# Conditional stream mixing, routed low-rank experts and paged attention with residual

A Trainium2 kernel in raw Bass, and a series of changes to it. Each change is traced through the code, then its result is given.

The 64 sequences are handled as 16 groups of four, 128 rows to a group, in stages named `prologue`, `mixing`, `splitting`, `projections` and `attention`. Each printed stage runs one program on each engine that it uses, and counting semaphores order the engines against each other as well as dependent instructions on one engine. In `projections` the Pool engine fills the pair `ra`, while the Vector engine rotates each block through the single buffer `rb` and writes the scaled result to the pair `rn`. In `attention` the routine `groups` walks the groups with buffers chosen by parity: the Pool engine gathers value rows through `idx`, the tensor engine scores and weighs, and the Vector engine adds a mask built from `iota` and takes the maximum.

## The inputs

The reference program's inputs, by name, type and shape:

~~~text
x: float32 [64, 32, 512]
itok_B_0_15: int32 [64]
itok_B_0_7: int32 [64]
itok_Bx16_0_63: int32 [64, 16]
itok_B_207_1644: int32 [64]
L0_cond_weights: float32 [16, 32, 32]
L1_cond_W: float32 [512, 512]
L1_cond_Wr: float32 [8, 512]
L1_cond_A: float32 [8, 16, 512]
L1_cond_B: float32 [8, 512, 16]
L2_cond_weights: float32 [16, 32, 32]
L3_cond_Wq: float32 [4096, 512]
L3_cond_Wk: float32 [1024, 512]
L3_cond_Wv: float32 [1024, 512]
L3_cond_Wo: float32 [512, 4096]
L3_cond_q_norm_w: float32 [128]
L3_cond_k_norm_w: float32 [128]
L3_cond_k_cache: float32 [64, 32, 8, 128]
L3_cond_v_cache: float32 [64, 32, 8, 128]
~~~

## The kernel

This version passes the check below. Parts that the changes do not touch are left out, as marked.

~~~python
from contextlib import ExitStack
import concourse.bass as bass
from concourse import mybir
from concourse.alu_op_type import AluOpType as ALU
F32, F16, BF16 = mybir.dt.float32, mybir.dt.float16, mybir.dt.bfloat16
I32, U32 = mybir.dt.int32, mybir.dt.uint32
ACT = mybir.ActivationFunctionType
AX = mybir.AxisListType
SP = mybir.EngineType.SP
RMAX = bass.bass_isa.ReduceOp.max
ds = bass.ds
P = 128
B, S, D = 64, 32, 512
BT = P // S
NT = B // BT
KD = D // P
SETS, MIX = 16, 32
E, R = 8, 16
ER = E * R
ROUTE = E + ER
HD, HQ, HK = 128, 32, 8
REP = HQ // HK
PAGES, PS, NPP = 64, 32, 16
L = PS * NPP
LK = L + S
LC = L // P
NQ, NKV = HQ * HD, HK * HD
NW = NQ + 2 * NKV
QB, KB, VB = NQ // D, NKV // D, NKV // D
ROT = QB + KB
BLK = ROT + VB
HB = D // HD
HALF = HD // 2
HALVES = ROT * HB
PG = HK * 2 * PS
EPS = 1e-6
SCALE = float(HD) ** -0.5
TOP = 2.0 ** 14
TINY = 2.0 ** -16
EXPONENT = 0x7F800000
MASKED = -1e30
LANG_BIAS, LORA = 5.0, 32.0 / 16.0
ROUND = 1.5 * 2.0 ** 23
TWO_PI = (6.28125, 0.0019350051879882812, 3.019916050561733e-07)
CH = 4096
SC = 1024
def after(eng, sem, value):
    if not isinstance(value, int) or value > 0:
        eng.wait_ge(sem, value)
def hold(eng, sem, value, passed):
    eng.wait_ge(sem, value)
    eng.sem_inc(passed, 1)
def conditional_residual(nc, x, cond_r, lang_r, len_r, lens, pages, pages_r, mix0, mix2, lin_t, router_t, a_t,
                         b_t, wq_t, wk_t, wv_t, wo_t, q_norm, k_norm, k_t, v_rows, inv_freq, out):
    x_v = x.rearrange("(t b) s d -> t (b s) d", b=BT)
    out_v = out.rearrange("(t b) s d -> t (b s) d", b=BT)
    x3_d = nc.dram_tensor("x3_scratch", (NT, P, D), F32).ap()
    k_d = nc.dram_tensor("k_parts", (PAGES, P, PG), F16).ap()
    v_d = nc.dram_tensor("v_parts", (PAGES * PS, HK * 2 * HD), F16).ap()
    wo_d = nc.dram_tensor("wo_parts", (P, HQ, 2, D), F16).ap()
    kn_d = nc.dram_tensor("k_new_parts", (B, P, PG), F16).ap()
    vn_d = nc.dram_tensor("v_new_parts", (B, P, NKV), BF16).ap()
    q_d = nc.dram_tensor("q_parts", (NT, QB, P, BT, 2 * HB * S), F16).ap()
    whole = ExitStack()
    with whole:
        def keep(name, shape, dt):
            return whole.enter_context(nc.sbuf_tensor(name, shape, dt))
# ... lines 68 to 80 left out
        with ab:
            def mid(name, shape, dt):
                return ab.enter_context(nc.sbuf_tensor(name, shape, dt))
# ... lines 84 to 88 left out
            with ExitStack() as mix:
                mt = lambda name, shape, dt: mix.enter_context(nc.sbuf_tensor(name, shape, dt))
# ... lines 91 to 104 left out
def prologue(nc, parts, cos, sin, wa, wb, blocks, g0, g2, bias, iota8, cond_r, lang_r, len_r, lens, pages,
# ... lines 106 to 114 left out
    with ctx:
        def sb(name, shape, dt):
            return ctx.enter_context(nc.sbuf_tensor("pro_" + name, shape, dt))
        def sem(name):
            return ctx.enter_context(nc.semaphore("pro_" + name))
        NBUF = 4
# ... lines 121 to 147 left out
        N_IN = 4 * 4 + 1 + 1 + 2 + 1
        @block.sync
        def _(sp):
            for r in range(BT):
                rows = slice(r * S, (r + 1) * S)
                for dst, src in ((cond_i, cond_r), (lang_i, lang_r), (len_i, len_r), (pages_i, pages_r)):
                    sp.dma_start(dst[rows, :], src[r:r + 1, :].to_broadcast([S, src.shape[1]])).then_inc(inputs, 16)
            sp.dma_start(lens_i[:, :], lens.rearrange("(o b) -> o b", o=1).to_broadcast([P, B])).then_inc(inputs, 16)
            sp.dma_start(page_row[:, :], pages.rearrange("(o b) j -> o (b j)", o=1)).then_inc(inputs, 16)
            for i, w in enumerate((q_norm, k_norm)):
                sp.dma_start(norms[:, i, :], w.rearrange("(o d) -> o d", o=1).to_broadcast([P, HD])).then_inc(inputs, 16)
            sp.dma_start(freq[:, :], inv_freq.rearrange("(o d) -> o d", o=1).to_broadcast([P, HALF])).then_inc(inputs, 16)
            for i, (_, src) in enumerate(sources):
                after(sp, scanned, i - NBUF + 1)
                dst = ring[:, i % NBUF, :]
                if len(src.shape) == 3:
                    dst = dst.rearrange("p (n m) -> p n m", m=src.shape[2])
                sp.dma_start(dst, src).then_inc(loaded[i % NBUF], 16)
        @block.gpsimd
        def _(pool):
            n = 0
            def step(ins):
                nonlocal n
                n += 1
                ins.then_inc(pool_chain, 1)
                pool.wait_ge(pool_chain, n)
            step(nc.gpsimd.memset(ident[:, :], 0.0))
            step(nc.gpsimd.affine_select(out=ident[:, :], in_=ident[:, :], compare_op=ALU.not_equal, fill=1.0,
# ... lines 176 to 185 left out
            nc.gpsimd.tensor_copy(row_f[:, :], row_i[:, :]).then_inc(made, 1)
            pool.wait_ge(ready, 1)
            for t in range(NT):
                for dst, src in ((g0, mix0), (g2, mix2)):
                    nc.gpsimd.indirect_dma_start(out=dst[:, t, :], out_offset=None, in_=src,
                                                 in_offset=bass.IndirectOffsetOnAxis(mix_idx[:, t:t + 1], 0)
                                                 ).then_inc(gathered, 16)
            pool.wait_ge(local, 1)
            nc.gpsimd.partition_all_reduce(mag[:, 0:4], pow2[:, 0:4], P, RMAX).then_inc(reduced, 1)
            pool.wait_ge(gathered, 2 * NT * 16)
        @block.vector
        def _(dve):
            n = 0
            def step(ins):
                nonlocal n
                n += 1
                ins.then_inc(chain, 1)
                dve.wait_ge(chain, n)
            v = nc.vector
            dve.wait_ge(inputs, N_IN * 16)
# ... lines 206 to 244 left out
            for i in range(len(sources)):
                dve.wait_ge(loaded[i % NBUF], 16 * (i // NBUF + 1))
                v.tensor_reduce(found[:, i:i + 1], ring[:, i % NBUF, :], AX.X, ALU.max,
                                apply_absolute_value=True).then_inc(scanned, 1)
            dve.wait_ge(scanned, len(sources))
            for col in range(4):
# ... lines 251 to 255 left out
            step(v.tensor_scalar(out=up[:, 0:1], in0=up[:, 0:1], scalar1=16.0, scalar2=None, op0=ALU.mult))
            v.tensor_tensor(pow2[:, 0:1], pow2[:, 0:1], up[:, 0:1], ALU.max).then_inc(local, 1)
            dve.wait_ge(reduced, 1)
            step(v.tensor_scalar(out=mag[:, :], in0=mag[:, :], scalar1=TINY, scalar2=None, op0=ALU.max))
# ... lines 260 to 276 left out
        def _(act):
            act.wait_ge(trig, 1)
            nc.scalar.activation(sin[:, :, :], angle[:, :, :], ACT.Sin)
            nc.scalar.activation(cos[:, :, :], fold[:, :, :], ACT.Sin).then_inc(tables, 1)
            act.wait_ge(tables, 1)
def mixing(nc, ident, blocks, g0, g2, bias, iota8, x_v, lin_t, router_t, a_t, b_t, x3_d):
    TI = 4
    ctx = ExitStack()
    with ctx:
        def sb(name, shape, dt):
            return ctx.enter_context(nc.sbuf_tensor("mix_" + name, shape, dt))
        def sem(name):
            return ctx.enter_context(nc.semaphore("mix_" + name))
# ... lines 290 to 298 left out
        x1t = [sb(f"x1t{j}", [P, D], F32) for j in range(TI)]
        logit = [sb(f"logit{j}", [P, E], F32) for j in range(TI)]
        top = [sb(f"top{j}", [P, 8], F32) for j in range(TI)]
        top_i = [sb(f"top_i{j}", [P, 8], U32) for j in range(TI)]
        top_f = [sb(f"top_f{j}", [P, 8], F32) for j in range(TI)]
        gate = [sb(f"gate{j}", [P, 3, E], F32) for j in range(TI)]
        w = [sb(f"w{j}", [P, 8], F32) for j in range(TI)]
        hg = [sb(f"hg{j}", [P, ER], F32) for j in range(TI)]
        hgt = [sb(f"hgt{j}", [P, P], F32) for j in range(TI)]
        ps = [ctx.enter_context(nc.psum_tensor(f"mix_ps{j}", [P, D], F32)) for j in range(TI)]
        base = [ctx.enter_context(nc.psum_tensor(f"mix_base{j}", [P, D], F32)) for j in range(TI)]
        consts, chain, passed = sem("consts"), sem("chain"), sem("passed")
        xin = [sem(f"xin{j}") for j in range(TI)]
        matrices, first, one, turned, one_t, lin_done = (sem(s) for s in (
            "matrices", "first", "x1", "x1_turned", "x1t", "lin"))
        margin, shares, gated, h_turned, hg_t, experts, two, last_mix, three = (sem(s) for s in (
            "margin", "shares", "gated", "h_turned", "hgt", "experts", "x2", "last_mix", "x3"))
        stored = [sem(f"stored{j}") for j in range(TI)]
        block = ctx.enter_context(nc.Block())
        @block.sync
        def _(sp):
            sp.dma_start(lin[:, :, :], lin_t.rearrange("(k p) o -> p k o", p=P)).then_inc(consts, 16)
            sp.dma_start(route[:, :, 0:E], router_t.rearrange("(k p) e -> p k e", p=P)).then_inc(consts, 16)
            sp.dma_start(route[:, :, E:ROUTE], a_t.rearrange("(k p) e -> p k e", p=P)).then_inc(consts, 16)
            sp.dma_start(low[:, :], b_t).then_inc(consts, 16)
            for j in range(TI):
                sp.dma_start(xa[j][:, :], x_v[j]).then_inc(xin[j], 16)
            with sp.Fori(0, NT - 2 * TI + 1, TI) as t:
                for j in range(TI):
                    sp.wait_ge(one, t + j + 1)
                    sp.dma_start(xa[j][:, :], x_v[ds(t + TI + j, 1)].rearrange("o p d -> (o p) d")
                                 ).then_inc(xin[j], 16)
                for j in range(TI):
                    sp.wait_ge(three, t + j + 1)
                    sp.dma_start(x3_d[ds(t + j, 1)].rearrange("o p d -> (o p) d"), xd[j][:, :]
                                 ).then_inc(stored[j], 16)
            for j in range(TI):
                sp.wait_ge(three, NT - TI + j + 1)
                sp.dma_start(x3_d[NT - TI + j], xd[j][:, :]).then_inc(stored[j], 16)
            for j in range(TI):
                sp.wait_ge(stored[j], 16 * (NT // TI + 1))
        @block.scalar
        def _(act):
            with act.Fori(0, NT - TI + 1, TI) as t:
                for j in range(TI):
                    act.wait_ge(turned, t + j + 1)
                    nc.scalar.activation(x1t[j][:, :], ps[j][:, :], ACT.Copy).then_inc(one_t, 1)
                for j in range(TI):
                    act.wait_ge(margin, t + j + 1)
                    nc.scalar.activation(w[j][:, 1:2], w[j][:, 0:1], ACT.Exp).then_inc(shares, 1)
                for j in range(TI):
                    act.wait_ge(h_turned, t + j + 1)
                    nc.scalar.activation(hgt[j][:, :], ps[j][:, 0:P], ACT.Copy).then_inc(hg_t, 1)
        @block.tensor
        def _(pe):
            mm = nc.tensor.matmul
            pe.wait_ge(consts, 4 * 16)
            with pe.Fori(0, NT - TI + 1, TI) as t:
                for j in range(TI):
                    pe.wait_ge(xin[j], 4 * t + 16)
                    pe.wait_ge(matrices, t + j + 1)
                    mm(ps[j][:, :], m0[j][:, :, :].rearrange("p b d -> p (b d)"), xa[j][:, :], start=True,
                       stop=True).then_inc(first, 1)
                for j in range(TI):
                    pe.wait_ge(one, t + j + 1)
# ... lines 364 to 367 left out
                for j in range(TI):
                    pe.wait_ge(one_t, t + j + 1)
                    for k in range(KD):
                        mm(ps[j][:, 0:ROUTE], x1t[j][:, k * P:(k + 1) * P], route[:, k, :], start=(k == 0),
                           stop=(k == KD - 1))
                        last = mm(base[j][:, :], x1t[j][:, k * P:(k + 1) * P], lin[:, k, :], start=(k == 0),
                                  stop=False)
                    last.then_inc(lin_done, 1)
                for j in range(TI):
                    pe.wait_ge(gated, t + j + 1)
                    nc.tensor.transpose(ps[j][:, 0:P], hg[j][:, :], ident[:, :]).then_inc(h_turned, 1)
                for j in range(TI):
                    pe.wait_ge(hg_t, t + j + 1)
                    mm(base[j][:, :], hgt[j][:, :], low[:, :], start=False, stop=True).then_inc(experts, 1)
                for j in range(TI):
                    pe.wait_ge(two, t + j + 1)
                    mm(ps[j][:, :], m2[j][:, :, :].rearrange("p b d -> p (b d)"), xc[j][:, :], start=True,
                       stop=True).then_inc(last_mix, 1)
        STEPS = 14
        @block.vector
        def _(dve):
            v = nc.vector
            for j in range(TI):
                dve.sem_inc(stored[j], 16)
            with dve.Fori(0, NT - TI + 1, TI) as t:
                n = [0]
                def step(op, alone=False):
                    for j in range(TI):
                        if alone:
                            hold(dve, chain, t * STEPS + (n[0] - 1) * TI + j + 1, passed)
                        else:
                            dve.wait_ge(chain, t * STEPS + (n[0] - 1) * TI + j + 1)
                        op(j).then_inc(chain, 1)
                    n[0] += 1
                for j in range(TI):
                    for m, g in ((m0, g0), (m2, g2)):
                        last = v.tensor_tensor(m[j][:, :, :], g[:, ds(t + j, 1), :].to_broadcast([P, BT, MIX]),
                                               blocks[:, :, :], ALU.mult)
                    last.then_inc(matrices, 1)
                for j in range(TI):
                    dve.wait_ge(first, t + j + 1)
                    v.tensor_tensor(xb[j][:, :], ps[j][:, :], xa[j][:, :], ALU.add).then_inc(one, 1)
                for j in range(TI):
                    dve.wait_ge(lin_done, t + j + 1)
                    v.tensor_tensor(logit[j][:, :], ps[j][:, 0:E], bias[:, ds(t + j, 1), :].rearrange(
                        "p o e -> p (o e)"), ALU.add).then_inc(chain, 1)
                n[0] = 1
                step(lambda j: v.max(top[j][:, :], logit[j][:, :]), alone=True)
                step(lambda j: v.max_index(top_i[j][:, :], top[j][:, :], logit[j][:, :]), alone=True)
                step(lambda j: v.tensor_copy(top_f[j][:, 0:2], top_i[j][:, 0:2]))
                step(lambda j: v.tensor_scalar(out=gate[j][:, 0, :], in0=iota8[:, :], scalar1=top_f[j][:, 0:1],
                                               scalar2=None, op0=ALU.is_equal))
                step(lambda j: v.tensor_scalar(out=gate[j][:, 1, :], in0=iota8[:, :], scalar1=top_f[j][:, 1:2],
                                               scalar2=None, op0=ALU.is_equal))
                step(lambda j: v.tensor_tensor(w[j][:, 0:1], top[j][:, 1:2], top[j][:, 0:1], ALU.subtract))
                for j in range(TI):
                    dve.wait_ge(chain, t * STEPS + (n[0] - 1) * TI + j + 1)
                    v.tensor_copy(w[j][:, 6:7], w[j][:, 0:1]).then_inc(margin, 1)
                for j in range(TI):
                    dve.wait_ge(shares, t + j + 1)
                    v.tensor_scalar(out=w[j][:, 2:3], in0=w[j][:, 1:2], scalar1=1.0, scalar2=None,
                                    op0=ALU.add).then_inc(chain, 1)
                n[0] += 1
                step(lambda j: v.reciprocal(w[j][:, 3:4], w[j][:, 2:3]))
                step(lambda j: v.tensor_scalar(out=w[j][:, 4:5], in0=w[j][:, 3:4], scalar1=LORA, scalar2=None,
                                               op0=ALU.mult))
                step(lambda j: v.tensor_tensor(w[j][:, 5:6], w[j][:, 4:5], w[j][:, 1:2], ALU.mult))
                step(lambda j: v.tensor_scalar(out=gate[j][:, 1, :], in0=gate[j][:, 1, :], scalar1=w[j][:, 5:6],
                                               scalar2=None, op0=ALU.mult))
                step(lambda j: v.scalar_tensor_tensor(out=gate[j][:, 2, :], in0=gate[j][:, 0, :],
                                                      scalar=w[j][:, 4:5], in1=gate[j][:, 1, :], op0=ALU.mult,
                                                      op1=ALU.add))
                step(lambda j: v.tensor_tensor(hg[j][:, :].rearrange("p (e r) -> p e r", r=R),
                                               ps[j][:, E:ROUTE].rearrange("p (e r) -> p e r", r=R),
                                               gate[j][:, 2, :].unsqueeze(2).to_broadcast([P, E, R]), ALU.mult))
                assert n[0] == STEPS
                for j in range(TI):
                    dve.wait_ge(chain, t * STEPS + (STEPS - 1) * TI + j + 1)
                    dve.sem_inc(gated, 1)
                for j in range(TI):
                    dve.wait_ge(experts, t + j + 1)
                    v.tensor_tensor(xc[j][:, :], base[j][:, :], xb[j][:, :], ALU.add).then_inc(two, 1)
                for j in range(TI):
                    dve.wait_ge(last_mix, t + j + 1)
                    dve.wait_ge(stored[j], 4 * t + 16)
                    v.tensor_tensor(xd[j][:, :], ps[j][:, :], xc[j][:, :], ALU.add).then_inc(three, 1)
def splitting(nc, up, wh, wl, wq_t, wk_t, wv_t, wo_t, k_t, v_rows, k_d, v_d, wo_d):
    ctx = ExitStack()
    with ctx:
        def sem(name):
            return ctx.enter_context(nc.semaphore("split_" + name))
        NB = 4
        raw = [ctx.enter_context(nc.sbuf_tensor(f"split_raw{i}", [P, SC], F32)) for i in range(NB)]
        two = [ctx.enter_context(nc.sbuf_tensor(f"split_two{i}", [P, 2 * SC], F16)) for i in range(NB)]
# ... lines 462 to 464 left out
        CK = SC // (HK * PS)
        CO = SC // D
        NC = PAGES // CK
        def one(tile, c):
            return tile[ds(c, 1)]
# ... lines 470 to 477 left out
        NWC = len(weights)
# ... lines 479 to 532 left out
        def _(act):
            for i, (w, at, k, c) in enumerate(weights):
                act.wait_ge(loaded[i % NB], 16 * (i // NB + 1))
                nc.scalar.activation(wh[:, k, at + c:at + c + SC], raw[i % NB][:, :], ACT.Copy,
                                     scale=up[:, 3:4]).then_inc(high, 1)
            for kind in range(3):
                act.sem_inc(stored[kind], 16)
            with act.Fori(0, NC) as c:
                for kind in range(3):
                    act.wait_ge(loaded[kind], 16 * c + 16 * (NWC // NB + 1))
                    act.wait_ge(stored[kind], 16 * c + 16)
                    a, h, _ = views(kind, kind)
                    nc.scalar.activation(h, a, ACT.Copy, scale=up[:, kind:kind + 1]).then_inc(high, 1)
        @block.vector
        def _(dve):
            for i, (w, at, k, c) in enumerate(weights):
                dve.wait_ge(high, i + 1)
                nc.vector.scalar_tensor_tensor(out=wl[:, k, at + c:at + c + SC], in0=raw[i % NB][:, :],
                                               scalar=up[:, 3:4], in1=wh[:, k, at + c:at + c + SC], op0=ALU.mult,
                                               op1=ALU.subtract).then_inc(low, 1)
            with dve.Fori(0, NC) as c:
                for kind in range(3):
                    dve.wait_ge(high, 3 * c + (NWC + kind + 1))
                    a, h, lo = views(kind, kind)
                    nc.vector.scalar_tensor_tensor(out=lo, in0=a, scalar=up[:, kind:kind + 1], in1=h,
                                                   op0=ALU.mult, op1=ALU.subtract).then_inc(low, 1)
def projections(nc, ident, ident16, up, down, vw, cos, sin, wa, wb, wh, wl, x3_d, q_d, kn_d, vn_d):
    ctx = ExitStack()
    with ctx:
        def sb(name, shape, dt):
            return ctx.enter_context(nc.sbuf_tensor("proj_" + name, shape, dt))
        def sem(name):
            return ctx.enter_context(nc.semaphore("proj_" + name))
# ... lines 566 to 582 left out
        blk = [ctx.enter_context(nc.psum_tensor(f"proj_blk{i}", [P, D], F32)) for i in range(3)]
        tq = [ctx.enter_context(nc.psum_tensor(f"proj_tq{i}", [P, D], F32)) for i in range(2)]
        xp = ctx.enter_context(nc.psum_tensor("proj_xp", [P, 2 * D], F16))
# ... lines 586 to 596 left out
        XSTEPS, CSTEPS = 7, 4
# ... lines 598 to 605 left out
        block = ctx.enter_context(nc.Block())
        def tiles(engine, body):
            body(0, 0)
            body(1, 1)
# ... lines 610 to 617 left out
        def _(sp):
            for i in range(2):
                sp.dma_start(x3[i][:, :], x3_d[i]).then_inc(xin[i], 16)
            def store_heads(t, n):
                idx = t * ROT + n
                sp.wait_ge(high, idx + 1)
                sp.wait_ge(low, idx + 1)
                src = turned[n % 2][:, :]
                if n < QB:
# ... lines 627 to 633 left out
            def body(t, p):
                for n in range(BLK):
                    if not is_tile(t, 0) and n < ROT:
                        store_heads(t - 1, n)
                    if n == 6 and not is_tile(t, NT - 2) and not is_tile(t, NT - 1):
                        sp.wait_ge(xhigh, t + 1)
                        sp.wait_ge(xlow, t + 1)
                        sp.dma_start(x3[p][:, :], x3_d[ds(t + 2, 1)].rearrange("o p d -> (o p) d")
                                     ).then_inc(xin[p], 16)
                sp.wait_ge(vmid, (t + 1) * VB)
                sp.wait_ge(vlow, (t + 1) * VB)
                for r, part in enumerate((0, 1, 2, 0)):
                    for b in range(BT):
                        sp.dma_start(vn_d[ds(t * BT + b, 1), r * S:(r + 1) * S, :].rearrange("o s c -> (o s) c"),
                                     vp[b * S:(b + 1) * S, part, :]).then_inc(v_out, 16)
# ... lines 649 to 655 left out
        def _(pe):
# ... lines 657 to 666 left out
            def turn_heads(t, n):
                idx = t * ROT + n
                pe.wait_ge(rn_done, idx + 1)
                after(pe, high, idx - 1)
                after(pe, low, idx - 1)
# ... lines 672 to 675 left out
            def body(t, p):
                pe.wait_ge(xt_done, t + 1)
                for n in range(BLK):
                    after(pe, blk_free, t * BLK + n - 2)
                    out = blk[n % 3][:, :]
                    cols = slice(n * D, (n + 1) * D)
                    for k in range(KD):
                        mm(out, xt[p][:, k, 0, :], wh[:, k, cols], start=(k == 0), stop=False)
                        mm(out, xt[p][:, k, 0, :], wl[:, k, cols], start=False, stop=False)
                        last = mm(out, xt[p][:, k, 1, :], wh[:, k, cols], start=False, stop=(k == KD - 1))
                    last.then_inc(blk_done, 1)
                    if not is_tile(t, 0) and n < ROT:
                        turn_heads(t - 1, n)
                    if n == ROT and not is_tile(t, NT - 1):
                        turn_x(t + 1, 1 - p)
# ... lines 691 to 695 left out
        def _(act):
# ... lines 697 to 701 left out
            def heads_high(t, n):
                idx = t * ROT + n
                act.wait_ge(tq_done, idx + 1)
                after(act, out_q[n % 2], (t * (ROT // 2) + n // 2) * 16)
                src, dst, _ = head_views(n)
                copy(dst, src).then_inc(high, 1)
# ... lines 708 to 736 left out
        @block.gpsimd
        def _(pool):
            g = nc.gpsimd
            def tables(t):
# ... lines 741 to 746 left out
                last.then_inc(tab_done, 1)
                pool.wait_ge(tab_done, t + 1)
            def first_product(t, p, n):
                idx = t * ROT + n
                after(pool, rn_done, idx - 1)
                pool.wait_ge(blk_free, t * BLK + n + 1)
                g.tensor_tensor(ra[n % 2][:, :].rearrange("p (h c) -> p h c", h=HB),
                                raw[p][:, n, :].rearrange("p (h c) -> p h c", h=HB),
                                ta[:, n // QB, :].unsqueeze(1).to_broadcast([P, HB, HD]), ALU.mult
                                ).then_inc(ra_done, 1)
            def rests(t, j):
                pool.wait_ge(blk_free, t * BLK + ROT + j + 1)
                g.tensor_tensor(v32[j][:, :], v32[j][:, :], vp[:, 0, j * D:(j + 1) * D], ALU.subtract
                                ).then_inc(rest1, 1)
                pool.wait_ge(vmid, t * VB + j + 1)
                g.tensor_tensor(vp[:, 2, j * D:(j + 1) * D], v32[j][:, :], vp[:, 1, j * D:(j + 1) * D],
                                ALU.subtract).then_inc(vlow, 1)
            def body(t, p):
                if not is_tile(t, 0):
                    tables(t - 1)
                    for n in range(ROT):
                        first_product(t - 1, 1 - p, n)
                for j in range(VB):
                    rests(t, j)
# ... lines 771 to 775 left out
        def _(dve):
# ... lines 777 to 780 left out
                def step(ins):
                    n[0] += 1
                    ins.then_inc(xchain, 1)
                    dve.wait_ge(xchain, t * XSTEPS + n[0])
# ... lines 785 to 809 left out
            def inverse(t, p):
                n = [0]
                def step(ins):
                    n[0] += 1
                    ins.then_inc(chain, 1)
                    dve.wait_ge(chain, t * CSTEPS + n[0])
                dve.wait_ge(ss_done, (t + 1) * ROT)
                v.tensor_scalar(out=ss[:, 1, :], in0=ss[:, 0, :], scalar1=1.0 / HD, scalar2=col[p][:, 5:6],
# ... lines 818 to 822 left out
                step(v.tensor_scalar(out=ss[:, 2, :], in0=ss[:, 2, :], scalar1=-0.5, scalar2=1.5, op0=ALU.mult,
                                     op1=ALU.add))
                v.tensor_tensor(inv[p][:, :], ss[:, 2, :], ss[:, 3, :], ALU.mult).then_inc(inv_done, 1)
                dve.wait_ge(inv_done, t + 1)
                assert n[0] == CSTEPS
            def rotate(t, p, n):
                idx = t * ROT + n
                src = raw[p][:, n, :].rearrange("p (h two c) -> p h two c", h=HB, two=2)
                dst = rb[:, :].rearrange("p (h two c) -> p h two c", h=HB, two=2)
                after(dve, rn_done, idx)
                for half in range(2):
                    table = tb[:, n // QB, half * HALF:(half + 1) * HALF].unsqueeze(1).to_broadcast([P, HB, HALF])
                    last = v.tensor_tensor(dst[:, :, half, :], src[:, :, 1 - half, :], table, ALU.mult)
                last.then_inc(bchain, 1)
                dve.wait_ge(bchain, 2 * idx + 1)
                dve.wait_ge(ra_done, idx + 1)
                v.tensor_tensor(rb[:, :], rb[:, :], ra[n % 2][:, :], ALU.add).then_inc(bchain, 1)
                dve.wait_ge(bchain, 2 * idx + 2)
                after(dve, tq_done, idx - 1)
                v.tensor_tensor(rn[n % 2][:, :].rearrange("p (h c) -> p h c", h=HB),
                                rb[:, :].rearrange("p (h c) -> p h c", h=HB),
                                inv[p][:, n * HB:(n + 1) * HB].unsqueeze(2).to_broadcast([P, HB, HD]), ALU.mult
                                ).then_inc(rn_done, 1)
            def heads_low(t, n):
                dve.wait_ge(high, t * ROT + n + 1)
                src, hi, lo = head_views(n)
                v.tensor_tensor(lo, src, hi, ALU.subtract).then_inc(low, 1)
            def body(t, p):
                if not is_tile(t, 0):
                    dve.wait_ge(tab_done, t)
                for n in range(BLK):
                    if not is_tile(t, 0) and n < ROT:
                        rotate(t - 1, 1 - p, n)
                    if n < ROT:
                        squares(t, n)
                    if not is_tile(t, 0) and 1 <= n <= ROT:
                        heads_low(t - 1, n - 1)
                    if not is_tile(t, NT - 1):
                        if n == 5:
                            scales(t + 1, 1 - p)
                        if n == ROT - 1:
                            x_low(t + 1, 1 - p)
                        if n == ROT:
                            keep_xt(t + 1, 1 - p)
                inverse(t, p)
# ... lines 868 to 877 left out
def attention(nc, ident16, cs, oscale, v_idx, lens_f, page_row, k_d, v_d, kn_d, vn_d, q_d, wo_d, x3_d, out_v):
    U = BT * HK
    QUAD = 4
    START = 4
    ctx = ExitStack()
    with ctx:
        def sb(name, shape, dt):
            return ctx.enter_context(nc.sbuf_tensor("att_" + name, shape, dt))
        def sem(name):
            return ctx.enter_context(nc.semaphore("att_" + name))
# ... lines 888 to 891 left out
        query = [sb(f"query{i}", [P, HK, 2, P], F16) for i in range(2)]
        idx = [sb(f"idx{i}", [P, LC], U32) for i in range(2)]
        iota = sb("iota", [P, L], F16)
        mask = [sb(f"mask{i}", [P, LK], F32) for i in range(2)]
        masked = [sb(f"masked{i}", [P, LK], F32) for i in range(2)]
        prob = [sb(f"prob{i}", [P, LK], F32) for i in range(2)]
# ... lines 898 to 902 left out
        tpl = [sb(f"tpl{i}", [P, L], F16) for i in range(2)]
        ot = [sb(f"ot{i}", [P, 2, HQ, P], BF16) for i in range(2)]
        res = [sb(f"res{i}", [P, D], F32) for i in range(2)]
        iota_i = masked[0][:, 0:L].bitcast(I32)
        sc = [ctx.enter_context(nc.psum_tensor(f"att_sc{i}", [P, 2 * D], F32)) for i in range(2)]
        tr_h = ctx.enter_context(nc.psum_tensor("att_tr_h", [P, 2 * D], F16))
        tr_l = ctx.enter_context(nc.psum_tensor("att_tr_l", [P, 2 * D], F16))
        o_ps = ctx.enter_context(nc.psum_tensor("att_o", [P, D], F32))
        y_ps = ctx.enter_context(nc.psum_tensor("att_y", [P, D], F32))
        wo_in, iota_int, iota_done, unmasked = sem("wo_in"), sem("iota_int"), sem("iota"), sem("unmasked")
        kq_in = [sem(f"keys_in{i}") for i in range(2)]
        vc_in = [sem(f"values_in{i}") for i in range(2)]
        vn_in = [sem(f"fresh_in{i}") for i in range(2)]
        x_in = [sem(f"x_in{i}") for i in range(2)]
        stored = [sem(f"stored{i}") for i in range(2)]
        idx_done, idx_seen, qk_seen = sem("idx"), sem("idx_seen"), sem("scores_seen")
        mask_done, qk_done, max_done, nb_done, exp_done = (sem(s) for s in (
            "mask", "scores", "max", "neg_max", "exp"))
        sum_chain, inv_done, ph_done, pl_done, pn_high = (sem(s) for s in (
            "sum_inverse", "sum_scale", "high", "low", "fresh_high"))
        tr_done, th_done, tl_done, pv_done = (sem(s) for s in ("turned", "high_kept", "low_kept", "weighted"))
        oh_done, ol_done, y_done, res_done = (sem(s) for s in ("out_high", "out_low", "projected", "result"))
        def quad_of_step(do, t, i, p):
            k = (i - 7) // QUAD
            if k < 0:
                do(t - 1, k + U // QUAD, 1 - p)
            else:
                do(t, k, p)
        def quad_views(k, p):
            bi, half = divmod(k, HK // QUAD)
            heads = slice(half * QUAD * REP, (half + 1) * QUAD * REP)
            src = o_ps[:, :].rearrange("p (h s) -> p h s", s=S)
            return src, [ot[p][:, a, heads, bi * S:(bi + 1) * S] for a in range(2)]
        block = ctx.enter_context(nc.Block())
        def groups(engine, body):
            body(0, 0, True)
            body(1, 1, False)
            with engine.Fori(2, NT - 1, 2) as t:
                body(t, 0, False)
                body(t + 1, 1, False)
        def heads_of_step(i):
            n = U - START
            j = i - START
            return range(j * HQ // n, (j + 1) * HQ // n) if j >= 0 else range(0)
        @block.sync
        def _(sp):
            def load(t, bi):
                p = bi % 2
                b = t * BT + bi
                after(sp, qk_done, (b - 1) * HK)
                for half in range(2):
                    _, pages = nc.values_load_multi_w_load_instructions(
# ... lines 955 to 966 left out
            def result(t, p):
                sp.wait_ge(res_done, t + 1)
                sp.dma_start(out_v[ds(t, 1)].rearrange("o p d -> (o p) d"), res[p][:, :]).then_inc(stored[p], 16)
            def body(t, p, first):
                for bi in range(BT):
                    load(t, bi)
                    if bi == 0 and first:
                        sp.dma_start(wo[:, :, :, :], wo_d).then_inc(wo_in, 16)
                after(sp, stored[p], 8 * t - 8 * p)
                sp.dma_start(res[p][:, :], x3_d[ds(t, 1)].rearrange("o p d -> (o p) d")).then_inc(x_in[p], 16)
                if not first:
                    result(t - 1, 1 - p)
            groups(sp, body)
            result(NT - 1, (NT - 1) % 2)
            for p in range(2):
                sp.wait_ge(stored[p], 16 * (NT // 2))
        @block.gpsimd
        def _(pool):
            g = nc.gpsimd
            g.iota(iota_i, pattern=[[1, L]], base=0, channel_multiplier=0).then_inc(iota_int, 1)
            pool.wait_ge(iota_int, 1)
            g.tensor_copy(iota[:, :], iota_i).then_inc(iota_done, 1)
            def body(t, gp, first):
                for bi in range(BT):
                    p = bi % 2
                    b = t * BT + bi
                    after(pool, pv_done, (b - 1) * HK)
                    g.tensor_copy(idx[p][:, :], v_idx[:, ds(b * LC, LC)]).then_inc(idx_done, 1)
                    hold(pool, idx_done, b + 1, idx_seen)
                    for c in range(LC):
                        g.indirect_dma_start(out=values[p][:, c].rearrange("p h two d -> p (h two d)"),
                                             out_offset=None, in_=v_d,
                                             in_offset=bass.IndirectOffsetOnAxis(idx[p][:, c:c + 1], 0)
                                             ).then_inc(vc_in[p], 16)
            groups(pool, body)
        @block.tensor
        def _(pe):
            mm = nc.tensor.matmul
            def scores(t, i):
# ... lines 1006 to 1014 left out
                old, new = sc[q][:, 0:L].rearrange("p (n s) -> p n s", s=PS), sc[q][:, L:LK]
                for a, k, kn, start, stop in ((qh, kh, nh, True, False), (qh, kl, nl, False, False),
                                              (ql, kh, nh, False, True)):
                    mm(old, a, k, start=start, stop=stop)
                    last = mm(new, a, kn, start=start, stop=stop)
                last.then_inc(qk_done, 1)
            def turn(n, q):
                pe.wait_ge(pl_done, n + 1)
# ... lines 1023 to 1031 left out
            def weigh(t, i):
# ... lines 1033 to 1043 left out
                for c in range(LC):
# ... lines 1045 to 1048 left out
                    mm(out, vl, th, start=False, stop=False)
                mm(out, fresh[p][:, h, :], tph[q][:, L:L + P], start=False, stop=True).then_inc(pv_done, 1)
            def project(t, p, h):
                if h == 0:
                    after(pe, res_done, t)
                if h == 0 or h == HQ // 2:
                    pe.wait_ge(ol_done, (t + 1) * (U // QUAD) - (1 if h == 0 else 0))
                for a, w, start, stop in ((0, 0, True, False), (0, 1, False, False), (1, 0, False, True)):
                    last = mm(y_ps[:, :], ot[p][:, a, h, :], wo[:, h, w, :], start=(h == 0 and start),
# ... lines 1058 to 1060 left out
            def body(t, p, first):
                for i in range(U):
                    scores(t, i)
                    if not first or i >= 2:
                        turn(t * U + i - 2, i % 2)
                    if not first or i >= 3:
                        weigh(*((t, i - 3) if i >= 3 else (t - 1, i - 3 + U)))
                    if not first:
                        for h in heads_of_step(i):
                            project(t - 1, 1 - p, h)
            pe.wait_ge(wo_in, 16)
            groups(pe, body)
            for i in (U, U + 1):
# ... lines 1074 to 1100 left out
            def body(t, p, first):
                for i in range(U):
                    n = t * U + i
                    if not first or i >= 1:
                        high(n - 1, (i - 1) % 2)
                    if i % QUAD == 3 and (not first or i > 3):
                        quad_of_step(out_high, t, i, p)
                    exps(n, i % 2)
                    if not first or i >= 2:
                        keep_low(n - 2, i % 2)
# ... lines 1111 to 1117 left out
        def _(dve):
            v = nc.vector
            def make_mask(t, bi):
                b = t * BT + bi
                v.tensor_scalar(out=mask[bi % 2][:, 0:L], in0=iota[:, :], scalar1=lens_f[:, ds(b, 1)],
                                scalar2=MASKED, op0=ALU.is_ge, op1=ALU.mult).then_inc(mask_done, 1)
            def maximum(t, i):
                bi, h = divmod(i, HK)
                q = i % 2
                n = t * U + i
                if h == 0:
                    make_mask(t, bi)
                    dve.wait_ge(mask_done, t * BT + bi + 1)
                after(dve, exp_done, n - 1)
                hold(dve, qk_done, n + 1, qk_seen)
                v.tensor_tensor_reduce(out=masked[q][:, :], in0=sc[q][:, 0:LK], in1=mask[bi % 2][:, :], scale=1.0,
                                       scalar=-3.0e38, op0=ALU.add, op1=ALU.max, accum_out=col[q][:, 0:1]
                                       ).then_inc(max_done, 1)
                dve.wait_ge(max_done, n + 1)
                v.tensor_scalar(out=col[q][:, 1:2], in0=col[q][:, 0:1], scalar1=cs[:, 1:2], scalar2=None,
                                op0=ALU.mult).then_inc(nb_done, 1)
            def inverse(n, q):
                dve.wait_ge(exp_done, n + 1)
                v.reciprocal(col[q][:, 3:4], col[q][:, 2:3]).then_inc(sum_chain, 1)
# ... lines 1142 to 1156 left out
            def keep_high(n, q):
                dve.wait_ge(tr_done, n + 1)
                after(dve, pv_done, n - 1)
                v.tensor_copy(tph[q][:, :], tr_h[:, 0:L + P]).then_inc(th_done, 1)
# ... lines 1161 to 1170 left out
            def body(t, p, first):
                for i in range(U):
                    n = t * U + i
                    if not first or i >= 1:
                        inverse(n - 1, (i - 1) % 2)
                    maximum(t, i)
                    if i % QUAD == 3 and (not first or i > 3):
                        quad_of_step(out_low, t, i, p)
                    if not first or i >= 1:
                        low(n - 1, (i - 1) % 2)
                    if not first or i >= 2:
                        keep_high(n - 2, i % 2)
                if not first:
                    result(t - 1, 1 - p)
            v.memset(mask[0][:, :], 0.0).then_inc(unmasked, 1)
            v.memset(mask[1][:, :], 0.0).then_inc(unmasked, 1)
            dve.wait_ge(unmasked, 2)
            dve.wait_ge(iota_done, 1)
            groups(dve, body)
            n = NT * U
            inverse(n - 1, 1)
            low(n - 1, 1)
            keep_high(n - 2, 0)
            keep_high(n - 1, 1)
            out_low(NT - 1, U // QUAD - 1, (NT - 1) % 2)
            result(NT - 1, (NT - 1) % 2)
def kernel(x, itok_B_0_15, itok_B_0_7, itok_Bx16_0_63, itok_B_207_1644, L0_cond_weights, L1_cond_W, L1_cond_Wr,
           L1_cond_A, L1_cond_B, L2_cond_weights, L3_cond_Wq, L3_cond_Wk, L3_cond_Wv, L3_cond_Wo,
           L3_cond_q_norm_w, L3_cond_k_norm_w, L3_cond_k_cache, L3_cond_v_cache):
    import numpy as np
    import concourse.bacc as bacc
    from concourse.bass_utils import run_bass_kernel_spmd
    def per_group(a):
        return np.asarray(a).reshape(NT, BT).T
# ... lines 1205 to 1231 left out
    for name, a in laid_out:
        a = np.ascontiguousarray(a)
        arrays["in_" + name] = a
        args.append(nc.dram_tensor("in_" + name, a.shape, mybir.dt.from_np(a.dtype), kind="ExternalInput").ap())
    args.append(nc.dram_tensor("out_0", (B, S, D), F32, kind="ExternalOutput").ap())
# ... lines 1237 to 1240 left out
~~~

## The check

Each version is built for the chip and then run in the instruction-level simulator with its race detector on. The run must end, and the outputs must be finite and agree with the reference within bounds. A version can fail by a data race (a PSUM bank conflict among them), a semaphore race, a deadlock, NaN or inf, wrong values, a read of memory that it has not written, or a refusal by the build. The simulator fills memory that was never written with NaN and refuses most reads of bytes that still belong to an earlier tile.

## Change 1, to the kernel above

~~~diff
--- before.py
+++ after.py
@@ -47,9 +47,6 @@
 def after(eng, sem, value):
     if not isinstance(value, int) or value > 0:
         eng.wait_ge(sem, value)
-def hold(eng, sem, value, passed):
-    eng.wait_ge(sem, value)
-    eng.sem_inc(passed, 1)
 def conditional_residual(nc, x, cond_r, lang_r, len_r, lens, pages, pages_r, mix0, mix2, lin_t, router_t, a_t,
                          b_t, wq_t, wk_t, wv_t, wo_t, q_norm, k_norm, k_t, v_rows, inv_freq, out):
     x_v = x.rearrange("(t b) s d -> t (b s) d", b=BT)
@@ -307,7 +304,7 @@
         hgt = [sb(f"hgt{j}", [P, P], F32) for j in range(TI)]
         ps = [ctx.enter_context(nc.psum_tensor(f"mix_ps{j}", [P, D], F32)) for j in range(TI)]
         base = [ctx.enter_context(nc.psum_tensor(f"mix_base{j}", [P, D], F32)) for j in range(TI)]
-        consts, chain, passed = sem("consts"), sem("chain"), sem("passed")
+        consts, chain = sem("consts"), sem("chain")
         xin = [sem(f"xin{j}") for j in range(TI)]
         matrices, first, one, turned, one_t, lin_done = (sem(s) for s in (
             "matrices", "first", "x1", "x1_turned", "x1t", "lin"))
@@ -391,11 +388,9 @@
                 dve.sem_inc(stored[j], 16)
             with dve.Fori(0, NT - TI + 1, TI) as t:
                 n = [0]
-                def step(op, alone=False):
+                def step(op):
                     for j in range(TI):
-                        if alone:
-                            hold(dve, chain, t * STEPS + (n[0] - 1) * TI + j + 1, passed)
-                        else:
+                        if n[0]:
                             dve.wait_ge(chain, t * STEPS + (n[0] - 1) * TI + j + 1)
                         op(j).then_inc(chain, 1)
                     n[0] += 1
@@ -412,8 +407,8 @@
                     v.tensor_tensor(logit[j][:, :], ps[j][:, 0:E], bias[:, ds(t + j, 1), :].rearrange(
                         "p o e -> p (o e)"), ALU.add).then_inc(chain, 1)
                 n[0] = 1
-                step(lambda j: v.max(top[j][:, :], logit[j][:, :]), alone=True)
-                step(lambda j: v.max_index(top_i[j][:, :], top[j][:, :], logit[j][:, :]), alone=True)
+                step(lambda j: v.max(top[j][:, :], logit[j][:, :]))
+                step(lambda j: v.max_index(top_i[j][:, :], top[j][:, :], logit[j][:, :]))
                 step(lambda j: v.tensor_copy(top_f[j][:, 0:2], top_i[j][:, 0:2]))
                 step(lambda j: v.tensor_scalar(out=gate[j][:, 0, :], in0=iota8[:, :], scalar1=top_f[j][:, 0:1],
                                                scalar2=None, op0=ALU.is_equal))
@@ -829,7 +824,6 @@
                 idx = t * ROT + n
                 src = raw[p][:, n, :].rearrange("p (h two c) -> p h two c", h=HB, two=2)
                 dst = rb[:, :].rearrange("p (h two c) -> p h two c", h=HB, two=2)
-                after(dve, rn_done, idx)
                 for half in range(2):
                     table = tb[:, n // QB, half * HALF:(half + 1) * HALF].unsqueeze(1).to_broadcast([P, HB, HALF])
                     last = v.tensor_tensor(dst[:, :, half, :], src[:, :, 1 - half, :], table, ALU.mult)
@@ -909,13 +903,13 @@
         tr_l = ctx.enter_context(nc.psum_tensor("att_tr_l", [P, 2 * D], F16))
         o_ps = ctx.enter_context(nc.psum_tensor("att_o", [P, D], F32))
         y_ps = ctx.enter_context(nc.psum_tensor("att_y", [P, D], F32))
-        wo_in, iota_int, iota_done, unmasked = sem("wo_in"), sem("iota_int"), sem("iota"), sem("unmasked")
+        wo_in, iota_done = sem("wo_in"), sem("iota")
         kq_in = [sem(f"keys_in{i}") for i in range(2)]
         vc_in = [sem(f"values_in{i}") for i in range(2)]
         vn_in = [sem(f"fresh_in{i}") for i in range(2)]
         x_in = [sem(f"x_in{i}") for i in range(2)]
         stored = [sem(f"stored{i}") for i in range(2)]
-        idx_done, idx_seen, qk_seen = sem("idx"), sem("idx_seen"), sem("scores_seen")
+        idx_done = sem("idx")
         mask_done, qk_done, max_done, nb_done, exp_done = (sem(s) for s in (
             "mask", "scores", "max", "neg_max", "exp"))
         sum_chain, inv_done, ph_done, pl_done, pn_high = (sem(s) for s in (
@@ -936,10 +930,10 @@
         block = ctx.enter_context(nc.Block())
         def groups(engine, body):
             body(0, 0, True)
-            body(1, 1, False)
-            with engine.Fori(2, NT - 1, 2) as t:
-                body(t, 0, False)
-                body(t + 1, 1, False)
+            with engine.Fori(1, NT - 2, 2) as t:
+                body(t, 1, False)
+                body(t + 1, 0, False)
+            body(NT - 1, 1, False)
         def heads_of_step(i):
             n = U - START
             j = i - START
@@ -983,8 +977,8 @@
         @block.gpsimd
         def _(pool):
             g = nc.gpsimd
-            g.iota(iota_i, pattern=[[1, L]], base=0, channel_multiplier=0).then_inc(iota_int, 1)
-            pool.wait_ge(iota_int, 1)
+            g.iota(iota_i, pattern=[[1, L]], base=0, channel_multiplier=0).then_inc(iota_done, 1)
+            pool.wait_ge(iota_done, 1)
             g.tensor_copy(iota[:, :], iota_i).then_inc(iota_done, 1)
             def body(t, gp, first):
                 for bi in range(BT):
@@ -992,7 +986,7 @@
                     b = t * BT + bi
                     after(pool, pv_done, (b - 1) * HK)
                     g.tensor_copy(idx[p][:, :], v_idx[:, ds(b * LC, LC)]).then_inc(idx_done, 1)
-                    hold(pool, idx_done, b + 1, idx_seen)
+                    pool.wait_ge(idx_done, b + 1)
                     for c in range(LC):
                         g.indirect_dma_start(out=values[p][:, c].rearrange("p h two d -> p (h two d)"),
                                              out_offset=None, in_=v_d,
@@ -1128,8 +1122,8 @@
                 if h == 0:
                     make_mask(t, bi)
                     dve.wait_ge(mask_done, t * BT + bi + 1)
+                dve.wait_ge(qk_done, n + 1)
                 after(dve, exp_done, n - 1)
-                hold(dve, qk_done, n + 1, qk_seen)
                 v.tensor_tensor_reduce(out=masked[q][:, :], in0=sc[q][:, 0:LK], in1=mask[bi % 2][:, :], scale=1.0,
                                        scalar=-3.0e38, op0=ALU.add, op1=ALU.max, accum_out=col[q][:, 0:1]
                                        ).then_inc(max_done, 1)
@@ -1182,10 +1176,9 @@
                         keep_high(n - 2, i % 2)
                 if not first:
                     result(t - 1, 1 - p)
-            v.memset(mask[0][:, :], 0.0).then_inc(unmasked, 1)
-            v.memset(mask[1][:, :], 0.0).then_inc(unmasked, 1)
-            dve.wait_ge(unmasked, 2)
-            dve.wait_ge(iota_done, 1)
+            v.memset(mask[0][:, :], 0.0).then_inc(iota_done, 1)
+            v.memset(mask[1][:, :], 0.0).then_inc(iota_done, 1)
+            dve.wait_ge(iota_done, 4)
             groups(dve, body)
             n = NT * U
             inverse(n - 1, 1)
~~~

The change replaces `hold` with plain waits, drops `rotate`'s `rn_done` wait, re-peels `groups`, and counts the iota, its copy and both `mask` memsets on `iota_done`. Two things are to be checked: whether `rb` is fully read by the previous `rn` multiply before `rotate` rewrites it, and whether `pool.wait_ge(iota_done, 1)` can be met only by the write of `iota_i`.

One call of `rotate` raises `bchain` twice, by the second half product and by the add. The `rn` multiply that reads `rb` last raises `rn_done` instead, so no `bchain` value of that call covers it. At t = 1 the call with n = 0 passes `bchain` at 2 and issues the multiply. The call with n = 1 writes `rb` at once, and its own waits all follow those writes. The first overwrite is ordered behind the add alone, so the multiply's read of `rb` is unprotected.

`iota_done` now gets four increments: the iota and its copy on the Pool engine, and two memsets on the Vector engine. `dve.wait_ge(iota_done, 4)` needs all of them. `pool.wait_ge(iota_done, 1)` needs any one, and the memset of `mask[0]`, issued ahead of that Vector wait, can supply it while the iota still writes `iota_i`. This is a second fault.

`attention` takes `vn_d`, which `projections` stores, so the race on `rb` is met first.

Verdict: it fails with a data race.

Result: the version failed with a data race.

~~~text
RaceCondition: Single-core race (core 0)
WRITE(proj_rb) without proper synchronization with prior op READ(proj_rb) which is DVE instruction #517, but this WRITE is only synchronized with DVE instructions through #516.
Prior Instruction I-4762 : DVE TensorTensor wait:S[proj_rotation_chain]>=2 out=[dt.float32@proj_rn0_set:[[512, 128], [1, 512]]] in=[dt.float32@proj_rb_set:[[512, 128], [1, 512]], dt.float32@proj_inv0_set:[[40, 128], [1, 4], [0, 128]]] op=AluOpType.mult  update:S[proj_rotated]++1
Current Instruction I-4765 : DVE TensorTensor out=[dt.float32@proj_rb_set:[[512, 128], [128, 4], [1, 64]]] in=[dt.float32@proj_raw0_set+576:[[5120, 128], [128, 4], [1, 64]], dt.float32@proj_tb_set:[[256, 128], [0, 4], [1, 64]]] op=AluOpType.mult 
~~~

## Change 2, to the kernel above

~~~diff
--- before.py
+++ after.py
@@ -936,10 +936,10 @@
         block = ctx.enter_context(nc.Block())
         def groups(engine, body):
             body(0, 0, True)
-            body(1, 1, False)
-            with engine.Fori(2, NT - 1, 2) as t:
-                body(t, 0, False)
-                body(t + 1, 1, False)
+            with engine.Fori(1, NT - 2, 2) as t:
+                body(t, 1, False)
+                body(t + 1, 0, False)
+            body(NT - 1, 1, False)
         def heads_of_step(i):
             n = U - START
             j = i - START
@@ -983,8 +983,8 @@
         @block.gpsimd
         def _(pool):
             g = nc.gpsimd
-            g.iota(iota_i, pattern=[[1, L]], base=0, channel_multiplier=0).then_inc(iota_int, 1)
-            pool.wait_ge(iota_int, 1)
+            g.iota(iota_i, pattern=[[1, L]], base=0, channel_multiplier=0).then_inc(iota_done, 1)
+            pool.wait_ge(iota_done, 1)
             g.tensor_copy(iota[:, :], iota_i).then_inc(iota_done, 1)
             def body(t, gp, first):
                 for bi in range(BT):
@@ -992,7 +992,7 @@
                     b = t * BT + bi
                     after(pool, pv_done, (b - 1) * HK)
                     g.tensor_copy(idx[p][:, :], v_idx[:, ds(b * LC, LC)]).then_inc(idx_done, 1)
-                    hold(pool, idx_done, b + 1, idx_seen)
+                    pool.wait_ge(idx_done, b + 1)
                     for c in range(LC):
                         g.indirect_dma_start(out=values[p][:, c].rearrange("p h two d -> p (h two d)"),
                                              out_offset=None, in_=v_d,
~~~

The change re-peels the loop in `groups`, counts both the write of `iota_i` and its copy on `iota_done`, and replaces the `hold` on `idx_done` with a plain wait. Two things are to be checked: whether `dve.wait_ge(iota_done, 1)` passes only after `iota` has been written, and whether every `indirect_dma_start` is issued only after the copy into `idx[p]` has finished.

Two Pool instructions now raise `iota_done`: the write of `iota_i` takes it to 1, and the `tensor_copy` into `iota` takes it to 2. The line `dve.wait_ge(iota_done, 1)` is unchanged, so it is met by the first, which says nothing about `iota`. Group 0 is still `body(0, 0, True)`. On the Vector engine its step i = 0 goes straight to `maximum`, whose first action for h == 0 is `make_mask`, and that reads `in0=iota[:, :]`. The wait on `qk_done` and the one on `mask_done` come later. The read can therefore meet the copy still writing.

For the gathers, each copy into `idx[p]` raises `idx_done` once, and the copy of sequence b is number b + 1. `pool.wait_ge(idx_done, b + 1)` stands between that copy and all `LC` = 4 gathers, so these stay behind it. The loop in `groups` covers 1 to 14 and then 15, in order.

What remains is a data race between the Pool engine's write of `iota` and the first mask.

Verdict: it fails with a data race.

Result: the version failed with a data race.

~~~text
RaceCondition: Single-core race (core 0)
READ(att_iota) without proper synchronization with prior op WRITE(att_iota) which is Pool instruction #340, but this READ is only synchronized with Pool instructions through #339.
Prior Instruction I-8164 :  PL TensorCopy wait:S[att_iota]>=1 out=[dt.float16@att_iota_set:[[512, 128], [1, 512]]] in=[dt.int32@att_masked0_set:[[544, 128], [1, 512]]]  update:S[att_iota]++1
[cut]
~~~

## Change 3, to the kernel above

~~~diff
--- before.py
+++ after.py
@@ -391,11 +391,9 @@
                 dve.sem_inc(stored[j], 16)
             with dve.Fori(0, NT - TI + 1, TI) as t:
                 n = [0]
-                def step(op, alone=False):
+                def step(op):
                     for j in range(TI):
-                        if alone:
-                            hold(dve, chain, t * STEPS + (n[0] - 1) * TI + j + 1, passed)
-                        else:
+                        if n[0]:
                             dve.wait_ge(chain, t * STEPS + (n[0] - 1) * TI + j + 1)
                         op(j).then_inc(chain, 1)
                     n[0] += 1
@@ -412,8 +410,8 @@
                     v.tensor_tensor(logit[j][:, :], ps[j][:, 0:E], bias[:, ds(t + j, 1), :].rearrange(
                         "p o e -> p (o e)"), ALU.add).then_inc(chain, 1)
                 n[0] = 1
-                step(lambda j: v.max(top[j][:, :], logit[j][:, :]), alone=True)
-                step(lambda j: v.max_index(top_i[j][:, :], top[j][:, :], logit[j][:, :]), alone=True)
+                step(lambda j: v.max(top[j][:, :], logit[j][:, :]))
+                step(lambda j: v.max_index(top_i[j][:, :], top[j][:, :], logit[j][:, :]))
                 step(lambda j: v.tensor_copy(top_f[j][:, 0:2], top_i[j][:, 0:2]))
                 step(lambda j: v.tensor_scalar(out=gate[j][:, 0, :], in0=iota8[:, :], scalar1=top_f[j][:, 0:1],
                                                scalar2=None, op0=ALU.is_equal))
~~~

The change removes the `alone` path from `step` in `mixing`, so `v.max` and `v.max_index` follow a plain `chain` wait, now under `if n[0]`. Two things are to be checked: whether a `chain` wait on a loop-dependent value builds directly ahead of `v.max` and `v.max_index` without `passed`, and whether `n[0]` is nonzero at every `step` call, so that no wait is skipped.

`hold` issued `eng.wait_ge(sem, value)` and then raised `passed`; the wait that remains has the same loop-dependent value, t * STEPS + (n[0] - 1) * TI + j + 1. The Trainium skill's page "VectorE: DVE Perf Modes" counts a wait among the instructions that the sequencer handles alone. The operands of `v.max` and `v.max_index` are `top[j]`, `top_i[j]` and `logit[j]`, with j a Python integer, so no register enters them. Their inputs count on `chain`: the add into `logit[j]` is increment j + 1 of the trip, and `v.max` is increment TI + j + 1. The two waits name exactly those numbers, and `passed` carries none of that order. Other calls of `step` already put such a wait directly ahead of `v.tensor_copy` and `v.tensor_scalar`, so it builds, and it orders both.

`n = [0]` is followed by `n[0] = 1` ahead of the first `step`. Each `step` adds 1, as does the line after the `shares` loop, so the calls see 1 to 6 and 8 to 13, and the assert finds 14. `if n[0]` is true at every call, and no wait is skipped.

Verdict: it passes the check.

Result: the version passed the check.
